# A change to a kernel

A Trainium2 kernel in Tile. Each change is traced through the code before it is run; then its result is given, and at the end why.

## The inputs

The reference program's inputs, by name, type and shape:

~~~text
x: float32 [32, 128, 128]
ctx_1024: float32 [32, 128, 128]
L0_attn_qn_w: float32 [128]
L0_attn_qn_b: float32 [128]
L0_attn_q_w: float32 [128, 128]
L0_attn_q_b: float32 [128]
L0_attn_kvn_w: float32 [128]
L0_attn_kvn_b: float32 [128]
L0_attn_kv_w: float32 [128, 256]
L0_attn_kv_b: float32 [256]
L0_attn_out_w: float32 [128, 128]
L0_attn_out_b: float32 [128]
L0_attn_ln_w: float32 [8]
L0_attn_ln_b: float32 [8]
L0_attn_rh_w: float32 [128, 1]
L0_attn_rh_b: float32 [1]
L0_xattn_w_kv: float32 [128, 2048]
L0_xattn_w_q: float32 [128, 1024]
L0_xattn_w_out1: float32 [1024, 128]
L0_xattn_w_out2: float32 [128, 128]
L0_xattn_gamma: float32 [128]
L0_ffn_router_weight: float32 [16, 128]
L0_ffn_e_bias: float32 [16]
L0_ffn_gate_w: float32 [16, 64, 128]
L0_ffn_up_w: float32 [16, 64, 128]
L0_ffn_down_w: float32 [16, 128, 64]
L0_ffn_sh_gate_w: float32 [128, 128]
L0_ffn_sh_up_w: float32 [128, 128]
L0_ffn_sh_down_w: float32 [128, 128]
L1_attn_w_qkv: float32 [384, 128]
L1_attn_w_out: float32 [128, 128]
L1_attn_sorf_signs: float32 [16, 4, 3, 64]
L1_attn_sorf_scales: float32 [16, 4, 64]
L1_xattn_w_q: float32 [128, 128]
L1_xattn_b_q: float32 [128]
L1_xattn_w_k: float32 [128, 128]
L1_xattn_b_k: float32 [128]
L1_xattn_w_v: float32 [128, 128]
L1_xattn_b_v: float32 [128]
L1_xattn_w_o: float32 [128, 128]
L1_xattn_b_o: float32 [128]
L1_ffn_gate_w: float32 [16, 128]
L1_ffn_expert_bias: float32 [16]
L1_ffn_w1: float32 [16, 128, 128]
L1_ffn_w2: float32 [16, 128, 128]
L1_ffn_w3: float32 [16, 128, 128]
L1_ffn_sw1: float32 [128, 128]
L1_ffn_sw2: float32 [128, 128]
L1_ffn_sw3: float32 [128, 128]
~~~

## The kernel

This version passes the check below. Parts that the changes do not touch are left out, as marked.

~~~python
from contextlib import ExitStack
import numpy as np
import concourse.bass as bass
import concourse.tile as tile
from concourse import mybir
from concourse._compat import with_exitstack
F32 = mybir.dt.float32
I32 = mybir.dt.int32
AF = mybir.ActivationFunctionType
ALU = mybir.AluOpType
AX = mybir.AxisListType
B, S, D = 32, 128, 128
T = B * S
GB = 4
GT = GB * S
NG = T // GT
NH, HD = 16, 8
XC, XD = 8, 64
E = 16
BIG = 1e30
def _constants():
    p = np.arange(128)
# ... lines 23 to 28 left out
    head = (p[:, None] // HD) == np.arange(NH)[None, :]
# ... lines 30 to 42 left out
    scale = np.power(f4(10.0), np.linspace(0.0, mel, 4, dtype=f4) / f4(2595.0)) - f4(1.0)
# ... lines 44 to 54 left out
def _swap(w):
    return w.reshape(*w.shape[:-1], -1, 2)[..., ::-1].reshape(w.shape)
def _layout(i):
    col = lambda v: np.asarray(v).reshape(128, 1)
    rows = lambda v, n: np.broadcast_to(np.asarray(v).reshape(1, -1), (128, n))
# ... lines 60 to 67 left out
    return {
        "par": {
# ... lines 70 to 77 left out
            "ln_w": col(np.tile(i["L0_attn_ln_w"], NH)),
            "ln_b": col(np.tile(i["L0_attn_ln_b"], NH)),
# ... lines 80 to 129 left out
def _spans(pieces):
    out, at = {}, 0
    for k, v in pieces.items():
        out[k] = (at, at + v.shape[1])
        at += v.shape[1]
    return out
class _Pieces:
    def __init__(self, tile_, spans):
        self.tile, self.spans = tile_, spans
    def __getitem__(self, name):
        a, b = self.spans[name]
        return self.tile[:, a:b]
@with_exitstack
def tile_decoder(ctx: ExitStack, tc: tile.TileContext, ins, spans, out: bass.AP, n_layers: int = 6):
    nc = tc.nc
    res = ctx.enter_context(tc.tile_pool(name="res", bufs=1))
    st = ctx.enter_context(tc.tile_pool(name="st", bufs=4))
    psum = ctx.enter_context(tc.tile_pool(name="psum", bufs=1, space=bass.MemoryType.PSUM))
    def sm(shape, name):
        return psum.tile(shape, F32, name=name, tag="sm", bufs=3)
    def sc(shape, name):
        return psum.tile(shape, F32, name=name, tag="sc", bufs=5)
    mm = nc.tensor.matmul
    def load(name, eng):
        n = ins[name].shape[1]
        t = res.tile([128, n], F32, name="in_" + name)
        eng.dma_start(out=t, in_=ins[name])
        return _Pieces(t, spans[name])
    x = [res.tile([128, GT], F32, name=f"x{g}") for g in range(NG)]
    cx = [res.tile([128, GT], F32, name=f"ctx{g}") for g in range(NG)]
    def load_groups(tiles, src, eng):
        for g in range(NG):
            eng.dma_start(out=tiles[g], in_=src[:, bass.ts(g, GT)])
    K = load("const", nc.sync)
    W0A = load("w0a", nc.scalar)
    P = load("par", nc.scalar)
    load_groups(x, ins["x"], nc.sync)
    W0X = load("w0x", nc.sync)
    load_groups(cx, ins["ctx"], nc.sync)
    W0F = load("w0f", nc.sync)
    W1A = load("w1a", nc.sync)
    W1X = load("w1x", nc.sync)
    W1F = load("w1f", nc.sync)
    ident = K["ident"]
    ones = res.tile([128, 128], F32, name="ones")
    nc.vector.memset(ones, 1.0)
    mean128 = res.tile([128, 1], F32, name="mean128")
    nc.vector.memset(mean128, 1.0 / 128)
    phi_bias = res.tile([128, 1], F32, name="phi_bias")
    nc.vector.memset(phi_bias, float(-0.5 * np.log(32.0)))
    def ring(n, shape, name, fill):
        tiles = [res.tile(shape, F32, name=f"{name}{k}") for k in range(n)]
        for t in tiles:
            fill(t)
        turn = [0]
        def take():
            turn[0] += 1
            return tiles[turn[0] % n]
        return take
    def ones_last(t):
        w = t.shape[-1]
        nc.gpsimd.memset(t[:, :, w - 1 : w], 1.0)
    v9 = ring(4, [128, NH, HD + 1], "v9_", ones_last)
    v65 = ring(2, [128, 2 * XC, XD + 1], "v65_", ones_last)
    m32 = ring(3, [128, 4, 32], "m32_", lambda t: nc.gpsimd.memset(t, 0.0))
    m64 = ring(3, [128, 2, 64], "m64_", lambda t: nc.gpsimd.memset(t, 0.0))
    def rsqrt(dst, src):
        n = src.shape[1]
        t = st.tile([128, n], F32, name=f"newton{n}")
        nc.vector.tensor_scalar(t.bitcast(I32), src.bitcast(I32), 1, None, ALU.logical_shift_right)
        nc.vector.tensor_scalar(dst.bitcast(I32), t.bitcast(I32), -1.0, float(0x5F3759DF), ALU.mult, ALU.add)
        for _ in range(3):
            nc.vector.scalar_tensor_tensor(t, dst, -0.5, dst, ALU.mult, ALU.mult)
            nc.vector.tensor_tensor(t, t, src, ALU.mult)
            nc.vector.scalar_tensor_tensor(dst, t, 1.5, dst, ALU.add, ALU.mult)
    def spread(r, nb, name):
        p = sm([128, nb * S], name)
        for b in range(nb):
            mm(p[:, bass.ts(b, S)], lhsT=r[:, b : b + 1].to_broadcast([128, 128]), rhs=ident, start=True, stop=True)
        return p
    def centered(wk, src):
        pc = sm([128, GT], "pc")
        mm(pc, lhsT=K["center"], rhs=src, start=True, stop=True)
        xc = wk.tile([128, GT], F32, name="xc", bufs=2)
        nc.scalar.copy(xc, pc)
        sq = wk.tile([128, GT], F32, name="sq", bufs=2)
        nc.scalar.activation(sq, pc, AF.Square)
        return xc, sq
    def variance(sq, nb, eps, extra=0):
        pv = sm([128, nb + extra], "pv")
        for b in range(nb):
            mm(pv[:, b : b + 1], lhsT=sq[:, bass.ts(b, S)], rhs=mean128, start=True, stop=True)
        ve = st.tile([128, nb], F32, name=f"ve{nb}")
        nc.vector.tensor_scalar(ve, pv[:, 0:nb], eps, None, ALU.add)
        return pv, ve
    def layernorm(wk, src, dst):
        xc, sq = centered(wk, src)
        _, ve = variance(sq, GB, 1e-5)
        r = st.tile([128, GB], F32, name="r")
        rsqrt(r, ve)
        pr = spread(r, GB, "pr")
        nc.vector.tensor_tensor(dst, xc, pr, ALU.mult)
    def four(ap):
        return ap.rearrange("p (b s) -> p b s", b=GB)
    def rep(ap, n, at):
        ap = ap.unsqueeze(at)
        shape = list(ap.shape)
        shape[at] = n
        return ap.to_broadcast(shape)
    def unnormalised(wk, po, n, width, name):
        rec = st.tile([128, n], F32, name="rec" + name)
        nc.vector.reciprocal(rec, po[:, :, width])
        a = wk.tile([128, n, width], F32, name="a" + name, bufs=3)
        nc.vector.tensor_tensor(a, po[:, :, 0:width], rep(rec, width, 2), ALU.mult)
        return a
    def attention8(wk, q, k, qb, kb, v, b, scale, bv, aT):
        tok = bass.ts(b, S)
        m = m32()
        for c in range(4):
            rows = slice(32 * c, 32 * c + 32)
            ps = sc([128, 4, S], "smax")
            mm(ps, lhsT=q[rows, tok], rhs=kb[rows, :, tok], start=True, stop=True)
            nc.vector.tensor_reduce(m[:, c, 0:4], ps, AX.X, ALU.max, negate=True)
        pm = sm([128, S], "pm")
        nc.tensor.transpose(pm, m.rearrange("p c r -> p (c r)"), ident)
        mb = wk.tile([128, 4, S], F32, name="mb", bufs=2)
        nc.vector.tensor_tensor(mb, rep(pm, 4, 1), rep(K["r_in_32"], S, 2), ALU.mult)
        po = sm([128, NH, HD + 1], "po")
        for c in range(4):
            rows = slice(32 * c, 32 * c + 32)
            ps = sc([128, 4, S], "scores")
            mm(ps, lhsT=ones[rows, :], rhs=mb[rows], start=True, stop=False)
            mm(ps, lhsT=k[rows, tok], rhs=qb[rows, :, tok], start=False, stop=True)
            e = wk.tile([128, 4, S], F32, name="e", bufs=4)
            nc.scalar.activation(e, ps, AF.Exp, scale=scale)
            for j in range(4):
                h = 4 * c + j
                mm(po[:, h, :], lhsT=e[:, j, :], rhs=v[:, h, :], start=True, stop=True)
        a = unnormalised(wk, po, NH, HD, "8")
        pt = sm([128, S], "pt")
        nc.tensor.transpose(pt, a.rearrange("p h d -> p (h d)"), ident)
        nc.scalar.activation(aT[:, tok], pt, AF.Identity, bias=bv)
    def values8(src, w, b):
        pv = sm([128, NH, HD], "pval")
        mm(pv, lhsT=src[:, bass.ts(b, S)], rhs=w, start=True, stop=True)
        v = v9()
        nc.vector.tensor_copy(v[:, :, 0:HD], pv)
        return v
    def add_projected(g, w, aT, bias):
        po = sm([128, GT], "proj")
        mm(po, lhsT=w, rhs=aT, start=True, stop=True)
        nc.vector.scalar_tensor_tensor(x[g], po, bias, x[g], ALU.add, ALU.add)
    def staggered(n, head, body):
        ready = head(0)
        for k in range(n):
            later = head(k + 1) if k + 1 < n else None
            body(k, ready)
            ready = later
    def l0_attn():
        wk = phase("l0a")
        scale = 1.0 / float(np.sqrt(HD))
        wf = wk.tile([128, 640], F32, name="wf", bufs=1)
        nc.vector.tensor_scalar(wf[:, 0:256], W0A.tile[:, 0:256], P["qn_w"], None, ALU.mult)
        nc.vector.tensor_scalar(wf[:, 256:640], W0A.tile[:, 256:640], P["kvn_w"], None, ALU.mult)
        pb = sm([128, 5], "pbias")
        for n in range(5):
            mm(
                pb[:, n : n + 1],
                lhsT=W0A.tile[:, bass.ts(n, 128)],
                rhs=P["qn_b"] if n < 2 else P["kvn_b"],
                start=True,
                stop=True,
            )
        bf = wk.tile([128, 5], F32, name="bf", bufs=1)
        nc.vector.tensor_tensor(bf, pb, P["bias5"], ALU.add)
        lnw4 = wk.tile([128, 4], F32, name="lnw4", bufs=1)
        nc.vector.tensor_scalar(lnw4, K["h_in_4"], P["ln_w"], None, ALU.mult)
        lnb4 = wk.tile([128, 4], F32, name="lnb4", bufs=1)
        nc.vector.tensor_scalar(lnb4, K["h_in_4"], P["ln_b"], None, ALU.mult)
        def head(g):
            xc, sq = centered(wk, x[g])
# ... lines 311 to 313 left out
            r1 = st.tile([128, GB], F32, name="r1")
            rsqrt(r1, ve)
            rad = st.tile([128, GB], F32, name="rad")
            nc.vector.tensor_tensor(rad, pv[:, GB:], r1, ALU.mult)
            nc.vector.tensor_scalar(rad, rad, P["rh_b"], 0.01, ALU.add, ALU.mult)
            nc.vector.tensor_scalar(rad, rad, 0.5, 2.0, ALU.max, ALU.min)
            rad2 = st.tile([128, GB], F32, name="rad2")
            nc.vector.tensor_tensor(rad2, rad, rad, ALU.mult)
            v2 = st.tile([128, GB], F32, name="v2")
# ... lines 323 to 325 left out
            r12 = st.tile([128, GB], F32, name="r12")
# ... lines 327 to 329 left out
            h = wk.tile([128, GT], F32, name="h", bufs=2)
            nc.vector.tensor_tensor(h, xc, pr, ALU.mult)
            heads = []
            for n, name in ((0, "q"), (2, "k")):
                t = []
                for s, table in ((n, "cos0"), (n + 1, "sin0")):
                    ps = sm([128, GT], "pqk")
                    mm(ps, lhsT=wf[:, bass.ts(s, 128)], rhs=h, start=True, stop=True)
                    y = wk.tile([128, GT], F32, name="rot" + table[:3], bufs=2)
# ... lines 339 to 346 left out
                yc = wk.tile([128, GT], F32, name="yc", bufs=2)
                nc.scalar.copy(yc, pc)
                ysq = wk.tile([128, GT], F32, name="sq", bufs=2)
                nc.scalar.activation(ysq, pc, AF.Square)
                p8 = sm([128, GB, NH], "p8")
                for b in range(GB):
                    mm(p8[:, b, :], lhsT=ysq[:, bass.ts(b, S)], rhs=K["mean8"], start=True, stop=True)
                f = st.tile([128, GB, NH], F32, name="f8")
                nc.vector.tensor_tensor(f, p8, rep(rad2, NH, 2), ALU.mult)
                nc.vector.tensor_scalar(f, f, 1e-5, None, ALU.add)
                f2 = st.tile([128, GB, NH], F32, name="f82")
                rsqrt(f2.rearrange("p b h -> p (b h)"), f.rearrange("p b h -> p (b h)"))
                nc.vector.tensor_tensor(f2, f2, rep(rad, NH, 2), ALU.mult)
                fx = wk.tile([128, GB * NH, HD], F32, name="fx", bufs=2)
                nc.scalar.copy(fx, rep(f2.rearrange("p b h -> p (b h)"), HD, 2))
                ps = sm([128, GT], "ps8")
                for b in range(GB):
                    mm(
                        ps[:, bass.ts(b, S)],
                        lhsT=fx[:, bass.ts(b, NH), :].rearrange("p h d -> p (h d)"),
                        rhs=ident,
                        start=True,
                        stop=True,
                    )
                nc.vector.tensor_tensor(yc, yc, ps, ALU.mult)
                plain = wk.tile([128, GT], F32, name=name, bufs=2)
                nc.vector.tensor_scalar(plain, yc, P["ln_w"], P["ln_b"], ALU.mult, ALU.add)
                by4 = wk.tile([128, 4, GT], F32, name=name + "b", bufs=2)
                for j in range(4):
                    w, c = lnw4[:, j : j + 1], lnb4[:, j : j + 1]
                    if j:
                        nc.scalar.activation(by4[:, j, :], yc, AF.Identity, bias=c, scale=w)
                    else:
                        nc.gpsimd.tensor_scalar(by4[:, j, :], yc, w, c, ALU.mult, ALU.add)
                heads += [plain, by4]
            return h, heads
        def body(g, made):
            h, (q, qb, k, kb) = made
            aT = wk.tile([128, GT], F32, name="aT", bufs=1)
            for b in range(GB):
                v = values8(h, wf[:, 512:640], b)
                attention8(wk, q, k, qb, kb, v, b, scale, bf[:, 4:5], aT)
            add_projected(g, W0A["o"], aT, P["out_b"])
        staggered(NG, head, body)
    def l0_xattn():
        wk = phase("l0x")
        scale = float(XD**-0.5)
        HB = 2
        HT = HB * S
        o2m = st.tile([128, 1], F32, name="o2m")
        nc.vector.tensor_reduce(o2m, W0X["o2"], AX.X, ALU.add)
        nc.vector.tensor_scalar(o2m, o2m, -1.0 / 128, None, ALU.mult)
        o2c = wk.tile([128, 128], F32, name="o2c", bufs=1)
        nc.vector.tensor_scalar(o2c, W0X["o2"], o2m, None, ALU.add)
        normed = {}
        def head(u):
            g, half = divmod(u, GB // HB)
            if half == 0:
                normed[g] = wk.tile([128, GT], F32, name="h", bufs=2)
                layernorm(wk, x[g], normed[g])
            cols = bass.ts(half, HT)
            qk = []
            for name, src in (("q", normed[g]), ("k", cx[g])):
                t = wk.tile([128, XC, HT], F32, name=name + "T", bufs=2)
                for c in range(0, XC, 2):
                    ps = sm([128, 2, HT], "pqk")
                    for d in range(2):
                        mm(
                            ps[:, d, :],
                            lhsT=W0X[name][:, bass.ts(c + d, 128)],
                            rhs=src[:, cols],
                            start=True,
                            stop=True,
                        )
                    if c % 4:
                        nc.vector.tensor_copy(t[:, c : c + 2, :], ps)
                    else:
                        nc.scalar.copy(t[:, c : c + 2, :], ps)
                qk.append(t)
            return qk
        def body(u, made):
            g, half = divmod(u, GB // HB)
            cols = bass.ts(half, HT)
            qT, kT = made
            aT = wk.tile([128, XC, HT], F32, name="aT", bufs=1)
            for b in range(HB):
                tok = bass.ts(b, S)
                v = v65()
                for n in range(2):
                    ps = sm([128, XC, XD], "pval")
                    mm(
                        ps,
                        lhsT=cx[g][:, half * HT + b * S : half * HT + (b + 1) * S],
                        rhs=W0X["v"][:, bass.ts(n, 512)],
                        start=True,
                        stop=True,
                    )
                    (nc.scalar.copy if n else nc.vector.tensor_copy)(v[:, bass.ts(n, XC), 0:XD], ps)
                m = m64()
                for n in range(2):
                    ps = [sc([128, 4, S], f"smax{r}") for r in range(2)]
                    for c in range(4):
                        for r in range(2):
                            rows = slice(64 * r, 64 * r + 64)
                            mm(
                                ps[r][:, c, :],
                                lhsT=qT[rows, 4 * n + c, tok],
                                rhs=kT[rows, 4 * n + c, tok],
                                start=True,
                                stop=True,
                            )
                    for r in range(2):
                        nc.vector.tensor_reduce(m[:, r, bass.ts(n, 4)], ps[r], AX.X, ALU.max, negate=True)
                pm = sm([128, S], "pm")
                nc.tensor.transpose(pm, m.rearrange("p r c -> p (r c)"), ident)
                mb = wk.tile([128, XC, S], F32, name="mb", bufs=2)
                nc.vector.tensor_tensor(mb, rep(pm, XC, 1), rep(K["r_in_64"], S, 2), ALU.mult)
                a = wk.tile([128, XC, 2, XD], F32, name="ax", bufs=2)
                for n in range(2):
                    ps = [sc([128, 4, S], f"scores{r}") for r in range(2)]
                    for r in range(2):
                        rows = slice(64 * r, 64 * r + 64)
                        mm(ps[r], lhsT=ones[rows, :], rhs=mb[rows, bass.ts(n, 4), :], start=True, stop=False)
                    for c in range(4):
                        for r in range(2):
                            rows = slice(64 * r, 64 * r + 64)
                            mm(
                                ps[r][:, c, :],
                                lhsT=kT[rows, 4 * n + c, tok],
                                rhs=qT[rows, 4 * n + c, tok],
                                start=False,
                                stop=(c == 3),
                            )
                    for r in range(2):
                        e = wk.tile([128, 4, S], F32, name="e", bufs=4)
                        nc.scalar.activation(e, ps[r], AF.Exp, scale=scale)
                        po = sm([128, 4, XD + 1], "po")
                        for c in range(4):
                            mm(
                                po[:, c, :],
                                lhsT=e[:, c, :],
                                rhs=v[:, 2 * (4 * n + c) + r, :],
                                start=True,
                                stop=True,
                            )
                        rec = st.tile([128, 4], F32, name="rec4")
                        nc.vector.reciprocal(rec, po[:, :, XD])
                        nc.vector.tensor_tensor(
                            a[:, bass.ts(n, 4), r, :], po[:, :, 0:XD], rep(rec, XD, 2), ALU.mult
                        )
                for n in range(2):
                    pt = sm([128, 4, S], "pt")
                    for c in range(4):
                        nc.tensor.transpose(
                            pt[:, c, :], a[:, 4 * n + c, :, :].rearrange("p r d -> p (r d)"), ident
                        )
                    nc.scalar.copy(aT[:, bass.ts(n, 4), tok], pt)
            po = sm([128, HT], "po1")
            for c in range(XC):
                mm(
                    po,
                    lhsT=W0X["o1"][:, bass.ts(c, 128)],
                    rhs=aT[:, c, :],
                    start=(c == 0),
                    stop=(c == XC - 1),
                )
            o1 = wk.tile([128, HT], F32, name="o1", bufs=2)
            nc.scalar.activation(o1, po, AF.Relu)
            pc = sm([128, HT], "po2")
            mm(pc, lhsT=o2c, rhs=o1, start=True, stop=True)
            yc = wk.tile([128, HT], F32, name="yc2", bufs=2)
            nc.scalar.copy(yc, pc)
            ysq = wk.tile([128, HT], F32, name="ysq2", bufs=2)
            nc.scalar.activation(ysq, pc, AF.Square)
            _, ve = variance(ysq, HB, 1e-5)
            r = st.tile([128, HB], F32, name="r2")
            rsqrt(r, ve)
            pr = spread(r, HB, "pr2")
            nc.vector.scalar_tensor_tensor(yc, yc, P["gamma"], pr, ALU.mult, ALU.mult)
            nc.vector.tensor_tensor(x[g][:, cols], x[g][:, cols], yc, ALU.add)
        staggered(NG * GB // HB, head, body)
    NBR = 8
    def pick(v, n, k, desc):
        m = v.shape[1]
        eq = st.tile([128, m, n], F32, name=f"eq{n}", bufs=2)
        top = st.tile([128, m], F32, name=f"top{n}", bufs=2)
        for _ in range(k):
            nc.vector.tensor_reduce(top, v, AX.X, ALU.max)
            nc.vector.tensor_tensor(eq, v, rep(top, n, 2), ALU.is_equal)
            nc.vector.tensor_tensor(eq, eq, rep(desc, m, 1), ALU.mult)
            nc.vector.tensor_reduce(top, eq, AX.X, ALU.max)
            nc.vector.tensor_tensor(eq, eq, rep(top, n, 2), ALU.is_equal)
            nc.vector.scalar_tensor_tensor(v, eq, -BIG, v, ALU.mult, ALU.add)
    def picked(v):
        nc.vector.tensor_scalar(v, v, -0.1 * BIG, None, ALU.is_lt)
    def route_groups(lg, wk):
        s = wk.tile([128, NBR, E], F32, name="s", bufs=2)
        nc.scalar.activation(s, lg, AF.Sigmoid)
        v = wk.tile([128, NBR, E], F32, name="v", bufs=2)
        nc.vector.tensor_tensor(v, s, rep(P["e_bias"], NBR, 1), ALU.add)
        v4 = v.rearrange("p b (q e) -> p (b q) e", e=4)
        pairs = wk.tile([128, NBR * 4, 6], F32, name="pairs", bufs=2)
        for d, at in ((1, 0), (2, 3), (3, 5)):
            w = 4 - d
            nc.vector.tensor_tensor(pairs[:, :, at : at + w], v4[:, :, 0:w], v4[:, :, d:4], ALU.add)
        gs = wk.tile([128, NBR, 4], F32, name="gs", bufs=2)
        nc.vector.tensor_reduce(gs.rearrange("p b q -> p (b q)"), pairs, AX.X, ALU.max)
        pick(gs, 4, 2, K["desc4"])
        picked(gs)
        nc.vector.tensor_tensor(v4, v4, rep(gs.rearrange("p b q -> p (b q)"), 4, 2), ALU.mult)
        pick(v, E, 4, K["desc16"])
        picked(v)
        nc.vector.tensor_tensor(v, v, s, ALU.mult)
        den = st.tile([128, NBR], F32, name="den")
# ... lines 561 to 563 left out
        comb = wk.tile([128, NBR, E], F32, name="comb", bufs=2)
        nc.vector.scalar_tensor_tensor(comb, v, 2.5, rep(den, E, 2), ALU.mult, ALU.mult)
        return comb
    def route_softmax(lg, wk):
        s = wk.tile([128, NBR, E], F32, name="s", bufs=2)
        nc.vector.tensor_copy(s, lg)
        v = wk.tile([128, NBR, E], F32, name="v", bufs=2)
# ... lines 571 to 575 left out
        top = st.tile([128, NBR], F32, name="rtop")
# ... lines 577 to 579 left out
        den = st.tile([128, NBR], F32, name="den")
        nc.vector.tensor_reduce(den, v, AX.X, ALU.add)
        nc.vector.reciprocal(den, den)
        comb = wk.tile([128, NBR, E], F32, name="comb", bufs=2)
        nc.vector.tensor_tensor(comb, v, rep(den, E, 2), ALU.mult)
        return comb
    def mixture(tag, W, route, per, last):
        wk = phase(tag)
        nch = E // per
        sel = wk.tile([E, E, 128 // per], F32, name="sel", bufs=1)
        nc.vector.tensor_copy(sel, rep(ident[0:E, 0:E], 128 // per, 2))
        sel = sel.rearrange("p e i -> p (e i)")
        hs = [wk.tile([128, GT], F32, name=f"hx{g}", bufs=1) for g in range(NG)]
        def head(n):
            lg = sm([128, NBR, E], "logits")
            for g in range(n * NBR // GB, (n + 1) * NBR // GB):
                layernorm(wk, x[g], hs[g])
                for b in range(GB):
                    mm(
                        lg[:, g * GB + b - n * NBR, :],
                        lhsT=hs[g][:, bass.ts(b, S)],
                        rhs=W["r"],
                        start=True,
                        stop=True,
                    )
            return route(lg, wk)
        def body(n, comb):
            for g in range(n * NBR // GB, (n + 1) * NBR // GB):
                experts(g, comb[:, bass.ts(g % (NBR // GB), GB), :])
        def experts(g, comb):
            pt = sm([E, GB, S], "pct")
            for b in range(GB):
                nc.tensor.transpose(pt[:, b, :], comb[:, b, :], ident)
            cT = wk.tile([E, GT], F32, name="cT", bufs=2)
            nc.scalar.copy(cT, pt.rearrange("p b s -> p (b s)"))
            y = sm([128, GT], "y")
            for c in range(nch + 1):
                if c < nch:
                    wg, wu, wd = (W[k][:, bass.ts(c, 128)] for k in "gud")
                else:
                    wg, wu, wd = W["sg"], W["su"], W["sd"]
                pg = sc([128, GT], "pg")
                mm(pg, lhsT=wg, rhs=hs[g], start=True, stop=True)
                pu = sc([128, GT], "pu")
                mm(pu, lhsT=wu, rhs=hs[g], start=True, stop=True)
                sg = wk.tile([128, GT], F32, name="sg", bufs=3)
                nc.scalar.activation(sg, pg, AF.Silu)
                nc.vector.tensor_tensor(sg, sg, pu, ALU.mult)
                if c < nch:
                    pb = sc([128, GT], "pcomb")
                    mm(
                        pb,
                        lhsT=sel[:, bass.ts(c, 128)],
                        rhs=cT,
                        start=True,
                        stop=True,
                    )
                    nc.vector.tensor_tensor(sg, sg, pb, ALU.mult)
                mm(y, lhsT=wd, rhs=sg, start=(c == 0), stop=(c == nch))
            nc.vector.tensor_tensor(x[g], x[g], y, ALU.add)
            if last:
                nc.sync.dma_start(out=out[:, bass.ts(g, GT)], in_=x[g])
        staggered(NG * GB // NBR, head, body)
    def l1_attn():
        wk = phase("l1a")
        NF = 32
        had = K["hadamard"][0:64, :]
        w1 = wk.tile([64, NH, HD], F32, name="fw1", bufs=1)
        nc.vector.tensor_tensor(w1, rep(P["s2"][0:64, :], HD, 2), rep(had[:, 0:HD], NH, 1), ALU.mult)
        p1 = sm([64, NH, HD], "fp1")
        mm(p1, lhsT=had, rhs=w1, start=True, stop=True)
        w2 = wk.tile([64, NH, HD], F32, name="fw2", bufs=1)
        nc.vector.tensor_tensor(w2, p1, rep(P["s3"][0:64, :], HD, 2), ALU.mult)
        p2 = sm([NF, NH, HD], "fp2")
        mm(p2, lhsT=had[:, 0:NF], rhs=w2, start=True, stop=True)
        w3 = wk.tile([NF, NH, HD], F32, name="fw3", bufs=1)
# ... lines 656 to 658 left out
        mh = wk.tile([128, NF], F32, name="mh", bufs=1)
        nc.vector.tensor_scalar(mh, p3, P["s1"], 1.0 / 4096, ALU.mult, ALU.mult)
        feat = wk.tile([128, NH, NF], F32, name="feat", bufs=1)
        nc.vector.tensor_tensor(feat, rep(mh, NH, 1), rep(K["head"], NF, 2), ALU.mult)
        nrm = wk.tile([128, NH, NF], F32, name="nrm", bufs=1)
        nc.vector.tensor_scalar(nrm, rep(K["head"], NF, 2), -0.5, None, ALU.mult)
        feat, nrm = (t.rearrange("p h f -> p (h f)") for t in (feat, nrm))
        def head(g):
            h = wk.tile([128, GT], F32, name="h", bufs=2)
            layernorm(wk, x[g], h)
            rot = []
            for name in "qk":
                t = []
                for w, table in ((name, "cos1"), (name + "s", "sin1")):
                    ps = sm([128, GT], "pqk")
                    mm(ps, lhsT=W1A[w], rhs=h, start=True, stop=True)
                    y = wk.tile([128, GT], F32, name="rot" + table[:3], bufs=2)
                    nc.vector.tensor_tensor(four(y), four(ps), rep(K[table], GB, 1), ALU.mult)
                    t.append(y)
                y = wk.tile([128, GT], F32, name="rot" + name, bufs=2)
                nc.gpsimd.tensor_tensor(y, t[0], t[1], ALU.add)
                y2 = wk.tile([128, GT], F32, name="rot2" + name, bufs=2)
                nc.scalar.activation(y2, y, AF.Square)
                rot += [y, y2]
            return h, rot
        def body(g, made):
            h, (q, q2, k, k2) = made
            qphi = wk.tile([128, 4, GT], F32, name="qphi", bufs=2)
            for c in range(4):
                ps = sc([128, GT], "pphi")
                mm(ps, lhsT=feat[:, bass.ts(c, 128)], rhs=q, start=True, stop=False)
                mm(ps, lhsT=nrm[:, bass.ts(c, 128)], rhs=q2, start=False, stop=True)
                nc.scalar.activation(qphi[:, c, :], ps, AF.Exp, bias=phi_bias)
            aT = wk.tile([128, GT], F32, name="aT", bufs=1)
            for b in range(GB):
                tok = bass.ts(b, S)
                v = values8(h, W1A["v"], b)
                ps = sc([128, 4, 128], "pkphi")
                mm(ps, lhsT=k[:, tok], rhs=feat, start=True, stop=False)
                mm(ps, lhsT=k2[:, tok], rhs=nrm, start=False, stop=True)
                kphi = wk.tile([128, 4, 128], F32, name="kphi", bufs=3)
                nc.scalar.activation(kphi, ps, AF.Exp, bias=phi_bias)
                pS = sm([128, 4, 4, HD + 1], "pS")
                for c in range(4):
                    mm(pS[:, c, :, :], lhsT=kphi[:, c, :], rhs=v[:, bass.ts(c, 4), :], start=True, stop=True)
                sb = wk.tile([128, 4, 4, HD + 1], F32, name="sb", bufs=3)
                nc.vector.tensor_tensor(sb, pS, rep(rep(K["q_of_32"], 4, 1), HD + 1, 3), ALU.mult)
                po = sm([128, NH, HD + 1], "po")
                for c in range(4):
                    mm(po[:, bass.ts(c, 4), :], lhsT=qphi[:, c, tok], rhs=sb[:, c, :, :], start=True, stop=True)
                den = st.tile([128, NH], F32, name="den16")
                nc.vector.tensor_scalar(den, po[:, :, HD], 1e-6, None, ALU.max)
                nc.vector.reciprocal(den, den)
                a = wk.tile([128, NH, HD], F32, name="a", bufs=3)
                nc.vector.tensor_tensor(a, po[:, :, 0:HD], rep(den, HD, 2), ALU.mult)
                pt = sm([128, S], "pt")
                nc.tensor.transpose(pt, a.rearrange("p h d -> p (h d)"), ident)
                nc.scalar.copy(aT[:, tok], pt)
            po = sm([128, GT], "proj")
            mm(po, lhsT=W1A["o"], rhs=aT, start=True, stop=True)
            nc.vector.tensor_tensor(x[g], x[g], po, ALU.add)
        staggered(NG, head, body)
    def l1_xattn():
        wk = phase("l1x")
        scale = 1.0 / float(np.sqrt(HD))
        def head(g):
            h = wk.tile([128, GT], F32, name="h", bufs=2)
            layernorm(wk, x[g], h)
            heads = []
            for name, src in (("q", h), ("k", cx[g])):
                ps = sm([128, GT], "pqk")
                mm(ps, lhsT=W1X[name], rhs=src, start=True, stop=True)
                plain = wk.tile([128, GT], F32, name=name, bufs=2)
                nc.scalar.activation(plain, ps, AF.Identity, bias=P["b_" + name])
                by4 = wk.tile([128, 4, GT], F32, name=name + "b", bufs=2)
                for j in range(4):
                    eng = nc.vector if j % 2 else nc.gpsimd
                    eng.tensor_scalar(by4[:, j, :], plain, K["h_in_4"][:, j : j + 1], None, ALU.mult)
                heads += [plain, by4]
            return heads
        def body(g, made):
            q, qb, k, kb = made
            aT = wk.tile([128, GT], F32, name="aT", bufs=1)
            for b in range(GB):
                v = values8(cx[g], W1X["v"], b)
                attention8(wk, q, k, qb, kb, v, b, scale, P["b_v"], aT)
            add_projected(g, W1X["o"], aT, P["b_o"])
        staggered(NG, head, body)
    phases = []
    def phase(name):
        return phases[-1].enter_context(tc.tile_pool(name=name, bufs=2, reuse_waits="tile"))
    layers = (
        l0_attn,
        l0_xattn,
        lambda: mixture("l0f", W0F, route_groups, 2, n_layers == 3),
        l1_attn,
        l1_xattn,
        lambda: mixture("l1f", W1F, route_softmax, 1, True),
    )
    for layer in layers[:n_layers]:
        with ExitStack() as stack:
            phases.append(stack)
            layer()
    if n_layers not in (3, 6):
        for g in range(NG):
            nc.sync.dma_start(out=out[:, bass.ts(g, GT)], in_=x[g])
def kernel(n_layers=6, **inputs):
    import concourse.bacc as _bacc
# ... lines 767 to 773 left out
    arrays["ctx"] = np.ascontiguousarray(np.asarray(inputs["ctx_1024"]).reshape(T, D).T)
    nc = _bacc.Bacc("TRN2", target_bir_lowering=False, num_devices=1)
    ins = {
        n: nc.dram_tensor(f"in_{n}_dram", a.shape, mybir.dt.from_np(a.dtype), kind="ExternalInput").ap()
        for n, a in arrays.items()
    }
    out = nc.dram_tensor("out_0_dram", (D, T), F32, kind="ExternalOutput").ap()
    with tile.TileContext(nc) as tc:
        tile_decoder(tc, ins, spans, out, n_layers)
    r = _run(nc, [{f"in_{n}_dram": a for n, a in arrays.items()}], core_ids=[0])
    return np.ascontiguousarray(r.results[0]["out_0_dram"].T).reshape(B, S, D)
~~~

## The check

Each version is built for the chip and then run in the instruction-level simulator with its race detector on. The run must end, and the outputs must be finite and agree with the reference within bounds. A version can fail by a data race, a semaphore race, a deadlock, NaN or inf, wrong values, a read of memory that it has not written, or a refusal by the build. The simulator fills memory that was never written with NaN and refuses most reads of bytes that still belong to an earlier tile. Tile gives a tile its slot at its first write; tiles of one tag take their slots in the order in which the code first writes them, while other ready work may be reordered; a deadlock over slots is found when the kernel is built.

## Change 1, to the kernel above

~~~diff
--- before.py
+++ after.py
@@ -150,9 +150,9 @@
     def sc(shape, name):
         return psum.tile(shape, F32, name=name, tag="sc", bufs=5)
     mm = nc.tensor.matmul
-    def load(name, eng):
+    def load(name, eng, tag=None):
         n = ins[name].shape[1]
-        t = res.tile([128, n], F32, name="in_" + name)
+        t = res.tile([128, n], F32, name="in_" + name, tag=tag or name)
         eng.dma_start(out=t, in_=ins[name])
         return _Pieces(t, spans[name])
     x = [res.tile([128, GT], F32, name=f"x{g}") for g in range(NG)]
@@ -164,12 +164,11 @@
     W0A = load("w0a", nc.scalar)
     P = load("par", nc.scalar)
     load_groups(x, ins["x"], nc.sync)
-    W0X = load("w0x", nc.sync)
+    W0X = load("w0x", nc.sync, "wide")
     load_groups(cx, ins["ctx"], nc.sync)
     W0F = load("w0f", nc.sync)
     W1A = load("w1a", nc.sync)
     W1X = load("w1x", nc.sync)
-    W1F = load("w1f", nc.sync)
     ident = K["ident"]
     ones = res.tile([128, 128], F32, name="ones")
     nc.vector.memset(ones, 1.0)
@@ -190,7 +189,7 @@
         w = t.shape[-1]
         nc.gpsimd.memset(t[:, :, w - 1 : w], 1.0)
     v9 = ring(4, [128, NH, HD + 1], "v9_", ones_last)
-    v65 = ring(2, [128, 2 * XC, XD + 1], "v65_", ones_last)
+    v65 = ring(3, [128, 2 * XC, XD + 1], "v65_", ones_last)
     m32 = ring(3, [128, 4, 32], "m32_", lambda t: nc.gpsimd.memset(t, 0.0))
     m64 = ring(3, [128, 2, 64], "m64_", lambda t: nc.gpsimd.memset(t, 0.0))
     def rsqrt(dst, src):
@@ -236,39 +235,6 @@
         shape = list(ap.shape)
         shape[at] = n
         return ap.to_broadcast(shape)
-    def unnormalised(wk, po, n, width, name):
-        rec = st.tile([128, n], F32, name="rec" + name)
-        nc.vector.reciprocal(rec, po[:, :, width])
-        a = wk.tile([128, n, width], F32, name="a" + name, bufs=3)
-        nc.vector.tensor_tensor(a, po[:, :, 0:width], rep(rec, width, 2), ALU.mult)
-        return a
-    def attention8(wk, q, k, qb, kb, v, b, scale, bv, aT):
-        tok = bass.ts(b, S)
-        m = m32()
-        for c in range(4):
-            rows = slice(32 * c, 32 * c + 32)
-            ps = sc([128, 4, S], "smax")
-            mm(ps, lhsT=q[rows, tok], rhs=kb[rows, :, tok], start=True, stop=True)
-            nc.vector.tensor_reduce(m[:, c, 0:4], ps, AX.X, ALU.max, negate=True)
-        pm = sm([128, S], "pm")
-        nc.tensor.transpose(pm, m.rearrange("p c r -> p (c r)"), ident)
-        mb = wk.tile([128, 4, S], F32, name="mb", bufs=2)
-        nc.vector.tensor_tensor(mb, rep(pm, 4, 1), rep(K["r_in_32"], S, 2), ALU.mult)
-        po = sm([128, NH, HD + 1], "po")
-        for c in range(4):
-            rows = slice(32 * c, 32 * c + 32)
-            ps = sc([128, 4, S], "scores")
-            mm(ps, lhsT=ones[rows, :], rhs=mb[rows], start=True, stop=False)
-            mm(ps, lhsT=k[rows, tok], rhs=qb[rows, :, tok], start=False, stop=True)
-            e = wk.tile([128, 4, S], F32, name="e", bufs=4)
-            nc.scalar.activation(e, ps, AF.Exp, scale=scale)
-            for j in range(4):
-                h = 4 * c + j
-                mm(po[:, h, :], lhsT=e[:, j, :], rhs=v[:, h, :], start=True, stop=True)
-        a = unnormalised(wk, po, NH, HD, "8")
-        pt = sm([128, S], "pt")
-        nc.tensor.transpose(pt, a.rearrange("p h d -> p (h d)"), ident)
-        nc.scalar.activation(aT[:, tok], pt, AF.Identity, bias=bv)
     def values8(src, w, b):
         pv = sm([128, NH, HD], "pval")
         mm(pv, lhsT=src[:, bass.ts(b, S)], rhs=w, start=True, stop=True)
@@ -285,6 +251,69 @@
             later = head(k + 1) if k + 1 < n else None
             body(k, ready)
             ready = later
+    def pipeline(n, *stages):
+        state = {}
+        for t in range(n + len(stages) - 1):
+            for k, stage in enumerate(stages):
+                if 0 <= t - k < n:
+                    state[t - k] = stage(t - k, state.get(t - k))
+    def grouped(head, per=GB):
+        made = {}
+        def get(u):
+            for h in (u // per, u // per + 1):
+                if h not in made and h < NG * GB // per:
+                    made[h] = head(h)
+            return made[u // per]
+        return get
+    def attention8(wk, head, w_v, bv, scale, finish):
+        made, aTs = grouped(head), {}
+        quarters = [slice(32 * c, 32 * c + 32) for c in range(4)]
+        def shifts(u, _):
+            g, b = divmod(u, GB)
+            tok = bass.ts(b, S)
+            _, q, _, _, kb = made(u)
+            m = m32()
+            for c, rows in enumerate(quarters):
+                ps = sc([128, 4, S], "smax")
+                mm(ps, lhsT=q[rows, tok], rhs=kb[rows, :, tok], start=True, stop=True)
+                nc.vector.tensor_reduce(m[:, c, 0:4], ps, AX.X, ALU.max, negate=True)
+            pm = sm([128, S], "pm")
+            nc.tensor.transpose(pm, m.rearrange("p c r -> p (c r)"), ident)
+            mb = wk.tile([128, 4, S], F32, name="mb", bufs=2)
+            nc.vector.tensor_tensor(mb, rep(pm, 4, 1), rep(K["r_in_32"], S, 2), ALU.mult)
+            return mb
+        def weights(u, mb):
+            g, b = divmod(u, GB)
+            tok = bass.ts(b, S)
+            src, _, qb, k, _ = made(u)
+            ps = [sc([128, 4, S], "scores") for _ in quarters]
+            for p, rows in zip(ps, quarters):
+                mm(p, lhsT=ones[rows, :], rhs=mb[rows], start=True, stop=False)
+            for p, rows in zip(ps, quarters):
+                mm(p, lhsT=k[rows, tok], rhs=qb[rows, :, tok], start=False, stop=True)
+            es = []
+            for p in ps:
+                es.append(wk.tile([128, 4, S], F32, name="e", bufs=8))
+                nc.scalar.activation(es[-1], p, AF.Exp, scale=scale)
+            return es, values8(src, w_v, b)
+        def average(u, made_):
+            g, b = divmod(u, GB)
+            es, v = made_
+            po = sm([128, NH, HD + 1], "po")
+            for h in range(NH):
+                mm(po[:, h, :], lhsT=es[h // 4][:, h % 4, :], rhs=v[:, h, :], start=True, stop=True)
+            rec = st.tile([128, NH], F32, name="rec16")
+            nc.vector.reciprocal(rec, po[:, :, HD])
+            a = wk.tile([128, NH, HD], F32, name="a", bufs=3)
+            nc.vector.tensor_tensor(a, po[:, :, 0:HD], rep(rec, HD, 2), ALU.mult)
+            pt = sm([128, S], "pt")
+            nc.tensor.transpose(pt, a.rearrange("p h d -> p (h d)"), ident)
+            if b == 0:
+                aTs[g] = wk.tile([128, GT], F32, name="aT", bufs=2)
+            nc.scalar.activation(aTs[g][:, bass.ts(b, S)], pt, AF.Identity, bias=bv)
+            if b == GB - 1:
+                finish(g, aTs.pop(g))
+        pipeline(NG * GB, shifts, weights, average)
     def l0_attn():
         wk = phase("l0a")
         scale = 1.0 / float(np.sqrt(HD))
@@ -379,15 +408,15 @@
                     else:
                         nc.gpsimd.tensor_scalar(by4[:, j, :], yc, w, c, ALU.mult, ALU.add)
                 heads += [plain, by4]
-            return h, heads
-        def body(g, made):
-            h, (q, qb, k, kb) = made
-            aT = wk.tile([128, GT], F32, name="aT", bufs=1)
-            for b in range(GB):
-                v = values8(h, wf[:, 512:640], b)
-                attention8(wk, q, k, qb, kb, v, b, scale, bf[:, 4:5], aT)
-            add_projected(g, W0A["o"], aT, P["out_b"])
-        staggered(NG, head, body)
+            return h, *heads
+        attention8(
+            wk,
+            head,
+            wf[:, 512:640],
+            bf[:, 4:5],
+            scale,
+            lambda g, aT: add_projected(g, W0A["o"], aT, P["out_b"]),
+        )
     def l0_xattn():
         wk = phase("l0x")
         scale = float(XD**-0.5)
@@ -424,83 +453,86 @@
                         nc.scalar.copy(t[:, c : c + 2, :], ps)
                 qk.append(t)
             return qk
-        def body(u, made):
-            g, half = divmod(u, GB // HB)
+        made, aTs = grouped(head, HB), {}
+        halves = [slice(64 * r, 64 * r + 64) for r in range(2)]
+        def shifts(u, _):
+            tok = bass.ts(u % HB, S)
+            qT, kT = made(u)
+            m = m64()
+            for n in range(2):
+                ps = [sc([128, 4, S], f"smax{r}") for r in range(2)]
+                for c in range(4):
+                    for p, rows in zip(ps, halves):
+                        cc = 4 * n + c
+                        mm(p[:, c, :], lhsT=qT[rows, cc, tok], rhs=kT[rows, cc, tok], start=True, stop=True)
+                for r in range(2):
+                    nc.vector.tensor_reduce(m[:, r, bass.ts(n, 4)], ps[r], AX.X, ALU.max, negate=True)
+            pm = sm([128, S], "pm")
+            nc.tensor.transpose(pm, m.rearrange("p r c -> p (r c)"), ident)
+            mb = wk.tile([128, XC, S], F32, name="mb", bufs=2)
+            nc.vector.tensor_tensor(mb, rep(pm, XC, 1), rep(K["r_in_64"], S, 2), ALU.mult)
+            return mb
+        def weights(u, mb):
+            tok = bass.ts(u % HB, S)
+            qT, kT = made(u)
+            es = []
+            for n in range(2):
+                ps = [sc([128, 4, S], f"scores{r}") for r in range(2)]
+                for p, rows in zip(ps, halves):
+                    mm(p, lhsT=ones[rows, :], rhs=mb[rows, bass.ts(n, 4), :], start=True, stop=False)
+                for c in range(4):
+                    for p, rows in zip(ps, halves):
+                        cc = 4 * n + c
+                        mm(p[:, c, :], lhsT=kT[rows, cc, tok], rhs=qT[rows, cc, tok], start=False, stop=(c == 3))
+                for p in ps:
+                    es.append(wk.tile([128, 4, S], F32, name="e", bufs=8))
+                    nc.scalar.activation(es[-1], p, AF.Exp, scale=scale)
+            v = v65()
+            for n in range(2):
+                ps = sm([128, XC, XD], "pval")
+                mm(
+                    ps,
+                    lhsT=cx[u // GB][:, bass.ts(u % GB, S)],
+                    rhs=W0X["v"][:, bass.ts(n, 512)],
+                    start=True,
+                    stop=True,
+                )
+                (nc.scalar.copy if n else nc.vector.tensor_copy)(v[:, bass.ts(n, XC), 0:XD], ps)
+            return es, v
+        def average(u, made_):
+            es, v = made_
+            a = wk.tile([128, XC, 2, XD], F32, name="ax", bufs=2)
+            for n in range(2):
+                for r in range(2):
+                    po = sm([128, 4, XD + 1], "po")
+                    for c in range(4):
+                        mm(
+                            po[:, c, :],
+                            lhsT=es[2 * n + r][:, c, :],
+                            rhs=v[:, 2 * (4 * n + c) + r, :],
+                            start=True,
+                            stop=True,
+                        )
+                    rec = st.tile([128, 4], F32, name="rec4")
+                    nc.vector.reciprocal(rec, po[:, :, XD])
+                    nc.vector.tensor_tensor(
+                        a[:, bass.ts(n, 4), r, :], po[:, :, 0:XD], rep(rec, XD, 2), ALU.mult
+                    )
+            if u % HB == 0:
+                aTs[u // HB] = wk.tile([128, XC, HT], F32, name="aT", bufs=1)
+            aT = aTs[u // HB]
+            for n in range(2):
+                pt = sm([128, 4, S], "pt")
+                for c in range(4):
+                    nc.tensor.transpose(
+                        pt[:, c, :], a[:, 4 * n + c, :, :].rearrange("p r d -> p (r d)"), ident
+                    )
+                nc.scalar.copy(aT[:, bass.ts(n, 4), bass.ts(u % HB, S)], pt)
+            if u % HB == HB - 1:
+                finish(u // HB, aTs.pop(u // HB))
+        def finish(w, aT):
+            g, half = divmod(w, GB // HB)
             cols = bass.ts(half, HT)
-            qT, kT = made
-            aT = wk.tile([128, XC, HT], F32, name="aT", bufs=1)
-            for b in range(HB):
-                tok = bass.ts(b, S)
-                v = v65()
-                for n in range(2):
-                    ps = sm([128, XC, XD], "pval")
-                    mm(
-                        ps,
-                        lhsT=cx[g][:, half * HT + b * S : half * HT + (b + 1) * S],
-                        rhs=W0X["v"][:, bass.ts(n, 512)],
-                        start=True,
-                        stop=True,
-                    )
-                    (nc.scalar.copy if n else nc.vector.tensor_copy)(v[:, bass.ts(n, XC), 0:XD], ps)
-                m = m64()
-                for n in range(2):
-                    ps = [sc([128, 4, S], f"smax{r}") for r in range(2)]
-                    for c in range(4):
-                        for r in range(2):
-                            rows = slice(64 * r, 64 * r + 64)
-                            mm(
-                                ps[r][:, c, :],
-                                lhsT=qT[rows, 4 * n + c, tok],
-                                rhs=kT[rows, 4 * n + c, tok],
-                                start=True,
-                                stop=True,
-                            )
-                    for r in range(2):
-                        nc.vector.tensor_reduce(m[:, r, bass.ts(n, 4)], ps[r], AX.X, ALU.max, negate=True)
-                pm = sm([128, S], "pm")
-                nc.tensor.transpose(pm, m.rearrange("p r c -> p (r c)"), ident)
-                mb = wk.tile([128, XC, S], F32, name="mb", bufs=2)
-                nc.vector.tensor_tensor(mb, rep(pm, XC, 1), rep(K["r_in_64"], S, 2), ALU.mult)
-                a = wk.tile([128, XC, 2, XD], F32, name="ax", bufs=2)
-                for n in range(2):
-                    ps = [sc([128, 4, S], f"scores{r}") for r in range(2)]
-                    for r in range(2):
-                        rows = slice(64 * r, 64 * r + 64)
-                        mm(ps[r], lhsT=ones[rows, :], rhs=mb[rows, bass.ts(n, 4), :], start=True, stop=False)
-                    for c in range(4):
-                        for r in range(2):
-                            rows = slice(64 * r, 64 * r + 64)
-                            mm(
-                                ps[r][:, c, :],
-                                lhsT=kT[rows, 4 * n + c, tok],
-                                rhs=qT[rows, 4 * n + c, tok],
-                                start=False,
-                                stop=(c == 3),
-                            )
-                    for r in range(2):
-                        e = wk.tile([128, 4, S], F32, name="e", bufs=4)
-                        nc.scalar.activation(e, ps[r], AF.Exp, scale=scale)
-                        po = sm([128, 4, XD + 1], "po")
-                        for c in range(4):
-                            mm(
-                                po[:, c, :],
-                                lhsT=e[:, c, :],
-                                rhs=v[:, 2 * (4 * n + c) + r, :],
-                                start=True,
-                                stop=True,
-                            )
-                        rec = st.tile([128, 4], F32, name="rec4")
-                        nc.vector.reciprocal(rec, po[:, :, XD])
-                        nc.vector.tensor_tensor(
-                            a[:, bass.ts(n, 4), r, :], po[:, :, 0:XD], rep(rec, XD, 2), ALU.mult
-                        )
-                for n in range(2):
-                    pt = sm([128, 4, S], "pt")
-                    for c in range(4):
-                        nc.tensor.transpose(
-                            pt[:, c, :], a[:, 4 * n + c, :, :].rearrange("p r d -> p (r d)"), ident
-                        )
-                    nc.scalar.copy(aT[:, bass.ts(n, 4), tok], pt)
             po = sm([128, HT], "po1")
             for c in range(XC):
                 mm(
@@ -524,7 +556,7 @@
             pr = spread(r, HB, "pr2")
             nc.vector.scalar_tensor_tensor(yc, yc, P["gamma"], pr, ALU.mult, ALU.mult)
             nc.vector.tensor_tensor(x[g][:, cols], x[g][:, cols], yc, ALU.add)
-        staggered(NG * GB // HB, head, body)
+        pipeline(NG * GB, shifts, weights, average)
     NBR = 8
     def pick(v, n, k, desc):
         m = v.shape[1]
@@ -735,16 +767,11 @@
                     eng = nc.vector if j % 2 else nc.gpsimd
                     eng.tensor_scalar(by4[:, j, :], plain, K["h_in_4"][:, j : j + 1], None, ALU.mult)
                 heads += [plain, by4]
-            return heads
-        def body(g, made):
-            q, qb, k, kb = made
-            aT = wk.tile([128, GT], F32, name="aT", bufs=1)
-            for b in range(GB):
-                v = values8(cx[g], W1X["v"], b)
-                attention8(wk, q, k, qb, kb, v, b, scale, P["b_v"], aT)
-            add_projected(g, W1X["o"], aT, P["b_o"])
-        staggered(NG, head, body)
-    phases = []
+            return cx[g], *heads
+        attention8(
+            wk, head, W1X["v"], P["b_v"], scale, lambda g, aT: add_projected(g, W1X["o"], aT, P["b_o"])
+        )
+    phases, late = [], {}
     def phase(name):
         return phases[-1].enter_context(tc.tile_pool(name=name, bufs=2, reuse_waits="tile"))
     layers = (
@@ -753,12 +780,14 @@
         lambda: mixture("l0f", W0F, route_groups, 2, n_layers == 3),
         l1_attn,
         l1_xattn,
-        lambda: mixture("l1f", W1F, route_softmax, 1, True),
+        lambda: mixture("l1f", late["w1f"], route_softmax, 1, True),
     )
     for layer in layers[:n_layers]:
         with ExitStack() as stack:
             phases.append(stack)
             layer()
+        if layer is l0_xattn:
+            late["w1f"] = load("w1f", nc.sync, "wide")
     if n_layers not in (3, 6):
         for g in range(NG):
             nc.sync.dma_start(out=out[:, bass.ts(g, GT)], in_=x[g])
~~~

### Trace

1. The diff in order, without judgement.
 - `load` gains `tag`; W0X goes to tag "wide", and the early W1F load is removed.
 - `v65` ring grows from 2 to 3 tiles (16 × 65 fp32, 4160 bytes each per partition).
 - `unnormalised` and the old `attention8` are removed.
 - `pipeline`, `grouped` and a three-stage `attention8` are added. They use PSUM tags "sc" (5) and "sm" (3), `e` with 8 buffers, `aT` with 2 and `rec16`.
 - `l0_attn`: `head` returns `h, *heads`, and `staggered` gives way to `attention8`.
 - `l0_xattn`: the body becomes `shifts`, `weights`, `average` and `finish`, with `grouped(head, HB)`.
 - `l1_xattn`: `head` returns `cx[g], *heads` and uses the new `attention8`.
 - `late["w1f"]` is loaded into "wide" after `l0_xattn`.

2. Is "wide" safe? W0X is first written at the start. Its printed readers are all in `l0_xattn`: `W0X["o2"]`, `W0X[name]`, `W0X["v"]` and `W0X["o1"]`. The second "wide" tile is created after `layer()` returns for `l0_xattn`, so every reader is already in the code and the DMA waits for their release. `mixture("l1f", late["w1f"], ...)` sits in a lambda and is evaluated two layers after `late` is filled. The name exists before its use, and `pool.tile` accepts tags of differing size, since slots take the largest.

3. Space. The `e` tag gains 4 × 2048 bytes, `v65` gains 4160 bytes, and `aT` in the 8-wide attentions gains 2048 bytes. Against that, one resident weight tile disappears into "wide". W0X alone is 4 × 1024 + 128 columns, at least 16896 bytes, and the smaller of the two weight tiles is what is saved. The exact total cannot be formed because `_layout` is partly left out; growth is about 14 KiB against a saving of comparable size.

4. `pipeline` indices. With n = 32 and three stages, t runs 0..33. At t = 0 only `shifts(0)` runs; at t = 1 `shifts(1)`, `weights(0)`; at t = 2 `shifts(2)`, `weights(1)`, `average(0)`; at t = 33 `average(31)`. `state[t - k]` carries each stage's result. Every stage is given what its predecessor returned: `mb`, then `(es, v)`.

5. Rings and small tags. `m32` has 3 tiles, and `m` is consumed inside `shifts`. `mb` has 2: mb(u) is read in `weights(u)`, one tick later and, in the code, after mb(u+1) is written, for which 2 suffice. `e` holds es(u) and es(u+1), 8 tiles, before `average(u)`. `v9` has 4 and `v65` has 3, with at most two live. These counts hold.

6. PSUM "sc". `weights` in the 8-wide attention takes four "scores" tiles out of 5. The preceding four "smax" are each released by their own `tensor_reduce`, so four slots become free without any help from `weights`. The accumulation pairs use separate tiles, so no second `start=True` touches another open group's bank. Closed by the reduces.

7. `grouped` in `l0_attn`, first trips. `made(0)` in `shifts(0)` calls `head(0)` and `head(1)`. Both slots of `h`, `q`, `k`, `qb`, `kb` (all `bufs=2`) are then held by groups 0 and 1. For u = 1..3, `u // per + 1` is 1, so nothing new is made.

8. The middle trip t = 4. `shifts(4)` calls `made(4)`; `u // per` is 1, so `head(2)` is emitted now. Only afterwards does the same t emit `weights(3)`, which reads group 0: `src, _, qb, k, _ = made(u)` with u = 3. Question: can `head(2)` obtain the `h` slot it needs?
 - `h = wk.tile([128, GT], F32, name="h", bufs=2)` for group 2 needs the slot of group 0's `h`.
 - Group 0's `h` is last read by `values8(src, w_v, b)` in `weights(3)`, whose matmul reads `src[:, bass.ts(b, S)]`.
 - That matmul is the first write of `pv = sm([128, NH, HD], "pval")`, a tile of tag "sm".
 - Earlier in the code, `head(2)` writes tiles of the same tag: `ps = sm([128, GT], "pqk")`, whose first write is `mm(ps, lhsT=wf[:, bass.ts(s, 128)], rhs=h, ...)`.
 - That matmul reads group 2's `h`.

9. Can reordering break the loop? First writes of one tag keep code order, so "pval" of u = 3 cannot take an "sm" slot before "pqk" of `head(2)`. "pqk" cannot be written before h(2). h(2) cannot be written before h(0) is released, and h(0) is not released before the "pval" matmul of u = 3 has read it. Each link is a printed line. More free "sm" slots would not help, since the order within the tag, not the count, binds. The left-out lines of `head` come before `h` and between "pqk" and the "yc" copy; they cannot move `weights(3)` before `head(2)`.

10. Was this present earlier? In the old `staggered`, `head(k + 1)` preceded `body(k)`, so with two buffers head(2) followed all of body(0), and h(0) had no later reader. The new code advances `head(2)` to before the last `weights` of group 0. That is one group too early for two `h` buffers.

11. The same question for `l0_xattn`. At t = 2, `head(2)` is emitted before `weights(1)`, which reads window 0's `qT`, `kT` (`bufs=2`). Those reads write "scores", tag "sc", behind the "smax" tiles of `shifts(2)`. Those read window 1 and need nothing from `head(2)`. The values matmul there reads `cx`, not a rotating tile. So window 0 can be released without an "sm" tile, and this place does not form the cycle. The `h` of `normed` is read only by heads, all earlier in the code.

12. `l1_xattn`. At t = 4, `weights(3)` reads `k` and `qb` of group 0 through "sc", and `values8` reads `cx[g]`, which is resident. Its `q` and `k` can be released without passing "sm". No cycle of the kind in step 8 appears. Only `l0_attn`, whose `src` is the rotating `h`, has it.

13. `aT`. In `attention8` it has two buffers and is finished at b = 3 before the next group's b = 0. In `l0_xattn` it has one buffer, and `finish` reads window w before window w+1's first copy in code order. Closed.

14. Weighing. The only fault found is the wait circle h(2) → h(0) release → "pval" of u = 3 → "pqk" of head(2) → h(2), in the first layer. It is independent of schedule, because it rests on code order within one tag and on two buffers. The forecast is a deadlock over slots, found while the kernel is built, before any value is computed.

Verdict before the run: it deadlocks (chance of passing: 4 in 100).

### Result

The version deadlocked.

~~~text
DeadlockException: Deadlock detected!
Tile in_w1f_8554 (needed by I-8555, InstDMACopy from kernel.py::156) is waiting for a slot of tag 'wide' of pool 'res' (bufs=1); all of that tag's slots are held by in_w0x_94.
Tile h_731 (needed by I-732, InstTensorTensor from kernel.py::360) is waiting for a slot of tag 'h' (without tag= or offset=, a tile's tag is its name) of pool 'l0a' (bufs=2); all of that tag's slots are held by h_219, h_384.
If the tiles on a line above must be live at the same time, raise bufs= for their tag or give some of them another tag.
  line 810, in kernel: with tile.TileContext(nc) as tc:
~~~

## Trying a fix

Step 8 of the trace found this fault. `h_731` is group 2's `h` in pool 'l0a', and `h_219` and `h_384` are those of groups 0 and 1. `in_w1f_8554` waits behind it, since the readers of `in_w0x_94` in `l0_xattn` come later.

~~~diff
--- before.py
+++ after.py
@@ -357,5 +357,5 @@
             nc.vector.tensor_tensor(r12, r12, r1, ALU.mult)
             pr = spread(r12, GB, "pr")
-            h = wk.tile([128, GT], F32, name="h", bufs=2)
+            h = wk.tile([128, GT], F32, name="h", bufs=3)
             nc.vector.tensor_tensor(h, xc, pr, ALU.mult)
             heads = []
~~~

Group 2's `h` gets a third slot, and group 3's needs group 0's only after `weights(3)`. `k` and `qb` of group 0 are released through tag "sc", so two buffers suffice. Space in this phase grows by 8192 + 4160 + 2048 + 2048 = 16448 bytes against at least 16896 saved by sharing "wide". The remaining risk is a second wait circle in the later phases that this one hid. Chance of passing: 85 in 100.

The patched version passed the check.

The run confirms that a third slot for `h` removes the circle and that the phases still fit. It confirms nothing for a chip, where the patched version was not run. The patch cures the fault for the check: every prefetch of `head` stays where the change put it, at a price of 2048 bytes per partition. Calling `values8` in `shifts`, ahead of the next trip's `head(2)`, is another place to mend; no run tested it.

## Why change 1 failed

Tile first-writes the tiles of one tag in code order, by the rule stated in the check, so a tile can wait on itself when the read that frees its slot writes a tile of another tag, and that tag has an earlier tile in the code that cannot be written without the waiting one. Here the waiting tile is group 2's `h`, the read is the "pval" matmul of u = 3, and the earlier tile is "pqk" of `head(2)`. Before the change `staggered` put `head(2)` after all of `body(0)`, so the last `values8` of group 0 already stood ahead of it. With three `h` slots, group 3 is the first to reuse one, at t = 8.

On a chip. The build stops while the instructions are being ordered, so no program exists and nothing reaches a chip.

The trace in hindsight. The forecast was right, by the real cause; steps 8 and 9 decided it.

Step 2 is false: "evaluated two layers after `late` is filled"; `late` is filled after the second layer and read in the sixth, four later. Step 10 is false: "one group too early"; for `h`, a call one trip later, at t = 5, already follows `weights(3)`.

Step 3's estimate of the growth holds: it is 14400 bytes in the 8-wide attentions. The saving is W0X's, at least 16896 bytes, since the printed pieces of W1F are wider.

The failing run names the wait for `h` of step 8; the order through tag "sm" is read from the printed lines, and the message does not name it. The patched version leaves every call of `head` where it was and passes, so it also bears out steps 11 and 12: the other two attentions form no such circle. Step 9 touched left-out lines of `head` without leaning on them.

To carry over. When a prefetch is moved ahead inside a software pipeline, find the last read of the tile whose slot it reuses, and check whether that read, or anything it must wait for, first writes a tile of some tag later in code order than a tile of that tag which the prefetch can write only once it has the slot.
